# A change to a kernel

A Trainium2 kernel in Tile for eight cores. Each change is traced through the code before it is run; then its result is given, and at the end why.

## The inputs

From the reference program:

~~~python
kernel_name = 'mk_adj_preln_d1_adj_128_044989'
_drawn_inputs = setup_float32
def setup_float32(seed: int = 0):
    np.random.seed(seed)
    _w = jnp.asarray
    def _rec_inputs():
        import jax
        import jax.numpy as jnp
        _gk = jax.random.key(0)
        x = -0.003407 + 1.001 * jax.random.normal(jax.random.fold_in(_gk, 1), (3327, 128), jnp.float32)
        _a = jax.random.bernoulli(jax.random.fold_in(_gk, 2), 0.00240457, (3327, 3327))
        _a = jnp.logical_or(_a, jnp.swapaxes(_a, -1, -2))
        _a = jnp.logical_or(_a, jnp.eye(3327, dtype=bool))
        _af = _a.astype(jnp.float32)
        _af = _af * jax.random.uniform(jax.random.fold_in(_gk, 3), (3327, 3327), jnp.float32, 0.05, 5.06092)
        adj = _af
        return x, adj
    x, adj = _rec_inputs()
    def _L0_gnn_setup():
        import jax, jax.numpy as jnp
        import numpy as np
        N = 1024
        D = 128
        H = 8
        key = jax.random.key(0)
        ks = jax.random.split(key, 7)
        s = (D * H) ** (-0.5)
        return {'x': jax.random.normal(ks[0], (N, D), dtype=jnp.float32), 'spatial_encoding': jax.random.normal(ks[1], (N, N), dtype=jnp.float32), 'edge_encoding': jax.random.normal(ks[2], (N, N), dtype=jnp.float32), 'Wq': jax.random.normal(ks[3], (D * H, D), dtype=jnp.float32) * s, 'Wk': jax.random.normal(ks[4], (D * H, D), dtype=jnp.float32) * s, 'Wv': jax.random.normal(ks[5], (D * H, D), dtype=jnp.float32) * s, 'Wo': jax.random.normal(ks[6], (D, D * H), dtype=jnp.float32) * s}
    _L0_gnn_all = _L0_gnn_setup()
    _L0_gnn_in = {k: v for k, v in _L0_gnn_all.items() if k in ('Wq', 'Wk', 'Wv', 'Wo', )}
    del _L0_gnn_all
    return {
        "x": x,
        "adj": adj,
        "L0_gnn_Wq": _L0_gnn_in["Wq"],
        "L0_gnn_Wk": _L0_gnn_in["Wk"],
        "L0_gnn_Wv": _L0_gnn_in["Wv"],
        "L0_gnn_Wo": _L0_gnn_in["Wo"],
    }
def setup_float32(seed=0):
    import zlib
    import numpy as np
    out = dict(_drawn_inputs(seed))
    spreads = {}
    factors = {'L0_gnn_Wq': 8.0, 'L0_gnn_Wk': 8.0}
    for name, (base, spread) in spreads.items():
        noise = np.random.default_rng([zlib.crc32(name.encode()), seed]).standard_normal(out[name].shape)
        drawn = base * np.exp(spread * noise) if base else spread * noise
        out[name] = jnp.asarray(drawn.astype(out[name].dtype))
    for name, factor in factors.items():
        out[name] = (out[name] * factor).astype(out[name].dtype)
    return out
def setup_inputs():
    return {k: jnp.asarray(v).astype(jnp.bfloat16) for k, v in setup_float32(0).items()}
~~~

## The kernel

This version passes the check below. Parts that the changes do not touch are left out, as marked.

~~~python
import concourse.bass as bass
import concourse.tile as tile
from concourse import mybir
BF = mybir.dt.bfloat16
F32 = mybir.dt.float32
ACTF = mybir.ActivationFunctionType
ALU = mybir.AluOpType
AX = mybir.AxisListType
N = 3327
NP = 3328
D = 128
NB = 26
GN = 4
NQ = NP // GN
J = NQ // 104
CH = 416
NCH = NQ // CH
HL = 64
NQUAD = HL // 4
RT = 13
EB = 11
LIMIT = 60.0
HS = N * 8
TILE = 131072
SEGS = [(4 * q * HS // TILE, min(RT, (4 * (q + 1) * HS + 519) // TILE + 1)) for q in range(NQUAD)]
SCALE = 128.0 ** -0.5
def input_shard_spec():
    return {}
def kernel(tc, ins, outs):
    nc = tc.nc
# ... lines 31 to 33 left out
    def geo(eng):
        pid = eng.partition_id()
        return pid // 4, pid % 4
    hg_s, ng_s = geo(nc.sync)
    hg_g, ng_g = geo(nc.gpsimd)
    from contextlib import ExitStack
    PE, ACT, DVE = mybir.EngineType.PE, mybir.EngineType.Activation, mybir.EngineType.DVE
    with ExitStack() as st0:
        cp = st0.enter_context(tc.sbuf_pool(name="const", bufs=1))
        dp = st0.enter_context(tc.tile_pool(name="dram", bufs=1, space=bass.MemoryType.DRAM))
        st = st0.enter_context(ExitStack())
        ps = st.enter_context(tc.psum_pool(name="ps", bufs=1))
        wp = st.enter_context(tc.sbuf_pool(name="work", bufs=2))
        ap_ = st.enter_context(tc.sbuf_pool(name="apool", bufs=3))
        st_adj = ExitStack()
        adjp = st_adj.enter_context(tc.sbuf_pool(name="adjp", bufs=5))
        ms = st0.enter_context(ExitStack())
        ms.enter_context(tc.manual_schedule(
            engines={PE, ACT, DVE, mybir.EngineType.Pool, mybir.EngineType.SP}))
        def sc_tile(shape, dt):
            return ps.tile(shape, dt, tag="sc", bufs=2, name="sc")
        def misc_tile(shape, dt):
            return ps.tile(shape, dt, tag="misc", bufs=1, name="misc")
        def a_tile():
            return ap_.tile([128, 12, CH], BF, tag="A", name="A")
        seg = [{c: dp.tile([(t1 - t0) * TILE + 40960], BF, name="seg%d%s" % (i, c)) for c in "qkv"}
               for i, (t0, t1) in enumerate(SEGS)]
        full = {c: dp.tile([RT * TILE + 40960], BF, name="full" + c) for c in "qkv"}
        oflat = dp.tile([(RT + 1) * TILE], BF, name="oflat")
        mtab = dp.tile([4], F32, name="mtab")
        xs = cp.tile([128, RT, D], BF, name="xs")
        xsrc = x[bass.ds(hg_s * 1663, RT * 128), :].rearrange("(t p) d -> p t d", p=128)
        wts = {}
        def load_w(c, w):
            wn = wp.tile([128, 8, D], BF, name="wn", bufs=4)
            nc.sync.dma_start(wn[:], w[:, :].rearrange("(p t) d -> p t d", p=128))
            wts[c] = wn
        def load_adj(j, an, pad=-30000.0, fill=False, eng=nc.gpsimd):
            r0 = ng_s * NQ + j
            eng.memset(an[0:104, N:NP], pad)
            if j < J - 1:
                nc.sync.dma_start(an[0:104, 0:N], adj[bass.ds(r0, 104, 8), :])
            else:
                nc.sync.dma_start(an[0:96, 0:N], adj[bass.ds(r0, 96, 8), :])
                nc.sync.dma_start(an[96:103, 0:N], adj[bass.ds(r0 + 96 * 8, 7, 8), :])
                nc.sync.dma_start(an[103:104, 0:N], adj[bass.ds((ng_s * 3327 + 2) // 4 + 831, 1), :])
            if fill:
                nc.sync.dma_start(an[104:112, 0:N], adj[0:8, :])
                nc.sync.dma_start(an[104:112, N:NP], adj[0:8, 0:1])
            return an
        def ad_tile(shape):
            return adjp.tile(shape, BF, tag="ad", name="ad")
# ... lines 86 to 88 left out
        identb = cp.tile([128, 128], BF, name="identb")
        identf = cp.tile([128, 128], F32, name="identf")
        nc.gpsimd.memset(identf[:], 0.0)
        nc.gpsimd.affine_select(out=identf[:], in_=identf[:], compare_op=ALU.not_equal, fill=1.0,
                                base=0, pattern=[[-1, 128]], channel_multiplier=1)
        eps = cp.tile([128, 1], F32, name="eps")
        nc.vector.memset(eps[:], 1e-5)
        nc.vector.tensor_copy(identb[:], identf[:])
        an_pro = [a_tile()[:].rearrange("p a b -> p (a b)") for j in range(3)]
        an_pro.append(wp.tile([128, NB, 128], BF, name="KT")[:].rearrange("p a b -> p (a b)"))
        load_adj(0, an_pro[0])
        load_w("v", Wv)
        load_adj(1, an_pro[1])
        load_adj(2, an_pro[2], fill=True)
        Kp = cp.tile([128, NB, 4, 32], BF, name="Kp")
        Qp = cp.tile([112, J, 4, 32], BF, name="Qp")
        Vp = [cp.tile([128, NB, 4, 32], BF, name="Vp%d" % i) for i in range(2)]
        nc.gpsimd.memset(Kp[:], 0.0)
        nc.gpsimd.memset(Qp[:], 0.0)
        nc.gpsimd.memset(Vp[0][:], 0.0)
        nc.gpsimd.memset(Vp[0][:, :, :, 8:9], 1.0)
        mv = cp.tile([128, RT, 2], F32, name="mv")
        rstd = cp.tile([128, RT, 1], F32, name="rstd")
        hT = cp.tile([128, RT * 128], BF, name="hT")
        def ln_stat(t):
            s6 = wp.tile([128, 6], F32, name="s6")
            nc.vector.bn_stats(s6[:], xs[:, t, :])
            nc.vector.bn_aggr(mv[:, t, :], s6[:])
        def ln_rstd(t0, t1):
            sd = wp.tile([128, RT, 1], F32, name="sd")
            nc.scalar.activation(sd[:, t0:t1, :], mv[:, t0:t1, 1:2], ACTF.Sqrt, bias=eps[:])
            nc.vector.reciprocal(rstd[:, t0:t1, :], sd[:, t0:t1, :])
        def ln_apply(t, h):
            nc.vector.tensor_scalar(h, xs[:, t, :], mv[:, t, 0:1], rstd[:, t, :], ALU.subtract, ALU.mult)
        WT = {}
        side = [0]
        def side_tile(shape, dt):
            side[0] += 1
            return misc_tile(shape, dt) if side[0] % 2 else ps.tile(shape, dt, tag="av", bufs=1, name="avp")
        def prep_w(c):
            pt = side_tile([128, 1024], BF)
            for t in range(8):
                nc.tensor.transpose(pt[:, t * 128:(t + 1) * 128], wts[c][:, t, :], identb[:])
            wt = cp.tile([128, 8, 128], BF, name="WT" + c)
            nc.vector.tensor_copy(wt[:], pt[:].rearrange("d (t p) -> d t p", t=8))
            WT[c] = wt[:].rearrange("d t p -> d p t")
        def store_rows(t, c, sb, which):
            for i, (t0, t1) in enumerate(SEGS):
                if t0 <= t < t1 and i in which:
                    nc.sync.dma_start(seg[i][c][(t - t0) * TILE:(t - t0 + 1) * TILE]
                                      .rearrange("(p f) -> p f", p=128), sb[:])
        def store_full(t, c, sb):
            nc.sync.dma_start(full[c][t * TILE:(t + 1) * TILE].rearrange("(p f) -> p f", p=128), sb[:])
        qk2 = {c: cp.tile([128, 128, 1], F32, name="max2" + c) for c in "qk"}
        for c in "qk":
            nc.gpsimd.memset(qk2[c][:], 0.0)
        def norms(c, sb):
            n2 = wp.tile([128, 128, 1], F32, name="n2", bufs=4)
            for u in range(2):
                sq = wp.tile([128, 64, 8], F32, name="sq", bufs=1)
                v = sb[:, u * 512:(u + 1) * 512].rearrange("p (n c) -> p n c", c=8)
                nc.gpsimd.tensor_tensor(sq[:], v, v, ALU.mult)
                for w in (4, 2):
                    nc.gpsimd.tensor_tensor(sq[:, :, 0:w], sq[:, :, 0:w], sq[:, :, w:2 * w], ALU.add)
                nc.gpsimd.tensor_tensor(n2[:, u * 64:(u + 1) * 64, :], sq[:, :, 0:1], sq[:, :, 1:2], ALU.add)
            return lambda: nc.vector.tensor_tensor(qk2[c][:], qk2[c][:], n2[:], ALU.max)
        def flush_upds():
            for upd in upds:
                upd()
            upds.clear()
            yield "free"
        def project(t, c):
            sb = wp.tile([128, 1024], BF, name="pj", bufs=3)
            for u in range(2):
                pp = misc_tile([128, 512], F32)
                nc.tensor.matmul(pp[:], hT[:, t * 128:(t + 1) * 128], WT[c][:, u * 64:(u + 1) * 64, :],
                                 start=True, stop=True)
                yield "dve"
                nc.vector.tensor_copy(sb[:, u * 512:(u + 1) * 512], pp[:])
                if u == 0:
                    yield "pe"
            store_rows(t, c, sb, range(NQUAD))
            store_full(t, c, sb)
            proj_done.add((t, c))
            if c in "qk":
                upds.append(norms(c, sb))
        proj_done = set((0, c) for c in "kqv")
        def project0(c):
            sb = wp.tile([128, 8, D], BF, name="wn", bufs=4)[:].rearrange("p t d -> p (t d)")
            for u in range(2):
                pp = side_tile([128, 512], F32)
                nc.tensor.matmul(pp[:], hT[:, 0:128], WT[c][:, u * 64:(u + 1) * 64, :], start=True, stop=True)
                (nc.vector.tensor_copy if u == 0 else nc.scalar.copy)(sb[:, u * 512:(u + 1) * 512], pp[:])
            store_rows(0, c, sb, [0])
            return sb
        def store0_rest(c):
            store_rows(0, c, sb0[c], range(1, NQUAD))
        def heads_view(t, base, rows, parts):
            return (t[bass.ds(base, 4 * HS)].rearrange("(a r) -> a r", a=4)[:, 0:rows * 8]
                    .rearrange("a (p f) -> p a f", p=parts))
        class Prep:
            def __init__(self, q):
                self.q = q
                self.base = hg_s * 512 + (4 * q * HS - SEGS[q][0] * TILE)
                self.KT = wp.tile([128, NB, 128], BF, name="KT")
                self.QT = wp.tile([128, J, 112], BF, name="QT")
                self.kn = wp.tile([128, 4, 208], BF, name="kn")
                self.vn = wp.tile([128, 4, 208], BF, name="vn")
                self.qn = wp.tile([104, 4, J * 8], BF, name="qn")
                self.vp = Vp[q % 2]
            def load_kv(self, c, dst):
                for a in range(4):
                    nc.sync.dma_start(dst[:, a, :], seg[self.q][c][bass.ds(self.base + a * HS, NP * 8)]
                                      .rearrange("(p f) -> p f", p=128))
            def load_k(self):
                self.load_kv("k", self.kn)
            def load_q(self):
                nc.sync.dma_start(self.qn[:], heads_view(seg[self.q]["q"], self.base + ng_s * (NQ * 8), NQ, 104))
            def load_v(self):
                self.load_kv("v", self.vn)
            def pads(self):
                nc.gpsimd.tensor_copy(Kp[:, :, :, 0:8], self.kn[:].rearrange("p a (b c) -> p b a c", c=8))
                nc.gpsimd.tensor_copy(Qp[0:104, :, :, 0:8], self.qn[:].rearrange("p a (b c) -> p b a c", c=8))
            def transposes(self):
                nc.sync.dma_start_transpose(self.KT[:], Kp[:].rearrange("p b a c -> p (b a c)"))
                nc.sync.dma_start_transpose(self.QT[:], Qp[:].rearrange("p b a c -> p (b a c)"))
            def transposes_pe(self):
                pt = sc_tile([128, 3, 1024], BF)
                for b in range(24):
                    nc.tensor.transpose(pt[:, b // 8, (b % 8) * 128:(b % 8 + 1) * 128],
                                        Kp[:, b].rearrange("p a c -> p (a c)"), identb[:])
                for g in range(3):
                    nc.vector.tensor_copy(self.KT[:, 8 * g:8 * g + 8, :],
                                          pt[:, g, :].rearrange("p (b k) -> p b k", k=128))
                pt = sc_tile([128, 2, 1024], BF)
                for b in range(24, NB):
                    nc.tensor.transpose(pt[:, 0, (b - 24) * 128:(b - 23) * 128],
                                        Kp[:, b].rearrange("p a c -> p (a c)"), identb[:])
                for j in range(J):
                    nc.tensor.transpose(pt[:, 1, j * 112:(j + 1) * 112],
                                        Qp[:, j].rearrange("p a c -> p (a c)"), identb[0:112, 0:112])
                nc.vector.tensor_copy(self.QT[:], pt[:, 1, 0:J * 112].rearrange("p (j q) -> p j q", q=112))
                nc.vector.tensor_copy(self.KT[:, 24:NB, :], pt[:, 0, 0:256].rearrange("p (b k) -> p b k", k=128))
            def pad_v(self):
                nc.gpsimd.tensor_copy(self.vp[:, :, :, 0:8], self.vn[:].rearrange("p a (b c) -> p b a c", c=8))
        def quad_prep(q):
            p = Prep(q)
            p.load_k()
            p.load_q()
            p.load_v()
            p.pads()
            p.transposes()
            p.pad_v()
            return p.KT, p.QT, p.vp
        E = cp.tile([128, NB, NQ], BF, name="E")
        def early_perm(j):
            anp = ad_tile([112, NB, 128])
            r = 104 if j < 2 else 112
            nc.vector.tensor_copy(anp[0:r], an_pro[j][0:r, 0:NP].rearrange("p (m b) -> p b m", b=NB))
            return anp
        def early_E(j, anp):
            pt = sc_tile([128, 3, 1024], BF)
            for b in range(NB):
                nc.tensor.transpose(pt[:, b // 9, (b % 9) * 104:(b % 9 + 1) * 104], anp[0:104, b, :],
                                    identb[0:104, 0:104])
            for g in range(3):
                nb = min(9, NB - 9 * g)
                nc.scalar.activation(E[:, 9 * g:9 * g + nb, j * 104:(j + 1) * 104],
                                     pt[:, g, 0:nb * 104].rearrange("p (b q) -> p b q", b=nb),
                                     ACTF.Exp, scale=2.0)
        def late_load(j):
            an = load_adj(j, ad_tile([112, NP]), fill=True, eng=nc.vector)
            yield
            anp = ad_tile([112, NB, 128])
            nc.vector.tensor_copy(anp[:], an[:].rearrange("p (m b) -> p b m", b=NB))
            et_load(j, anp)
        def et_load(j, anp):
            ets[j] = ad_tile([128, NB, 112])
            nc.sync.dma_start_transpose(ets[j][:], anp[:].rearrange("p b m -> p (b m)"))
        def late_exp(j, g):
            nb = min(9, NB - g)
            nc.scalar.activation(E[:, g:g + nb, j * 104:(j + 1) * 104], ets[j][:, g:g + nb, 0:104],
                                 ACTF.Exp, scale=2.0)
        late = {2: [lambda: next(lgen[4], 0)], 6: [lambda: next(lgen[5], 0)], 7: [lambda: next(lgen[6])],
                15: [lambda: next(lgen[6], 0), lambda: next(lgen[7])], 22: [lambda: next(lgen[7], 0)]}
        for j, i0 in ((3, 1), (4, 13), (5, 17), (6, 23), (7, 31)):
            for n in range(3):
                late.setdefault(i0 + n, []).append(lambda j=j, n=n: late_exp(j, 9 * n))
        h01 = wp.tile([128, 2, D], BF, name="h01", bufs=1)
        ln_stat(0)
        ln_stat(1)
        ln_rstd(0, 2)
        for t in range(2):
            ln_apply(t, h01[:, t, :])
        pt0 = sc_tile([128, 256], BF)
        for t in range(2):
            nc.tensor.transpose(pt0[:, t * 128:(t + 1) * 128], h01[:, t, :], identb[:])
        nc.vector.tensor_scalar_max(hT[:, 0:256], pt0[:], 0.0)
        prep_w("k")
        prep_w("q")
        sb0 = {"k": project0("k")}
        sb0["q"] = project0("q")
        load_adj(3, an_pro[3], fill=True)
        anp0 = early_perm(0)
        p0 = Prep(0)
        p0.load_k()
        p0.load_q()
        early_E(0, anp0)
        anp1 = early_perm(1)
        anp2 = early_perm(2)
        prep_w("v")
        early_E(1, anp1)
        ets = {}
        et_load(2, anp2)
        anp3 = early_perm(3)
        sb0["v"] = project0("v")
        p0.pads()
        et_load(3, anp3)
        p0.load_v()
        p0.transposes_pe()
        upds = [norms(c, sb0[c]) for c in "qk"]
        for g in range(0, NB, 9):
            late_exp(2, g)
        p0.pad_v()
        prepped = p0.KT, p0.QT, p0.vp
        lgen = {j: late_load(j) for j in range(4, J)}
        next(lgen[4])
        next(lgen[5])
        zt = cp.tile([128, 256], BF, name="zt")
        nc.vector.memset(zt[:], 0.0)
# ... lines 319 to 327 left out
        wo_n = wp.tile([128, 8, 128], BF, name="wn", bufs=4)
        nc.sync.dma_start(wo_n[:], Wo[:, :].rearrange("p (t k) -> p t k", t=8))
        m4 = cp.tile([1, 4], F32, name="m4")
        nc.gpsimd.memset(m4[:], 1.0)
        nc.gpsimd.memset(m4[:, 3:4], 0.0)
        qmask = cp.tile([104, J], F32, name="qmask")
        nc.gpsimd.memset(qmask[:], 1.0)
        def setup_rest():
            nc.gpsimd.dma_start(mtab[:].rearrange("(o f) -> o f", o=1), m4[:])
            nc.gpsimd.dma_start(qmask[103:104, J - 1:J], mtab[bass.ds(ng_g, 1)].rearrange("(o f) -> o f", o=1))
            for t in range(RT + 1):
                nc.gpsimd.dma_start(oflat[t * TILE:(t + 1) * TILE].rearrange("(p r f) -> p r f", p=128, f=256),
                                    zt[:].unsqueeze(1).broadcast_to([128, 4, 256]))
                yield
            for c in "qkv":
                store_full(0, c, sb0[c])
                yield
        def prep_wo():
            pt = misc_tile([128, 1024], BF)
            for t in range(8):
                nc.tensor.transpose(pt[:, t * 128:(t + 1) * 128], wo_n[:, t, :], identb[:])
                if t % 4 == 3:
                    yield "pe" if t == 3 else "dve"
            nc.vector.tensor_copy(WTo[:], pt[:].rearrange("p (t d) -> p t d", t=8))
        WTo = cp.tile([128, 8, 128], BF, name="WTo")
        ysend = cp.tile([128, EB * 128 + 8], BF, name="ysend")
        ylast = cp.tile([128, RT - EB, 128], BF, name="ylast")
        groups = []
        for q in range(NQUAD):
            for c in range(NCH):
                for m0 in range(0, NB, 3):
                    nm = min(3, NB - m0)
                    for g0 in range(0, 4 * nm, 3):
                        groups.append((q, c, m0, nm, g0, min(3, 4 * nm - g0)))
        osbs = {}
        stored = set()
        ydone = set()
        tail = every11 = None
        def finish_unit(q, c, avp):
            avs = wp.tile([128, CH], F32, name="avs")
            nc.vector.tensor_copy(avs[:], avp[:])
            yield "pe"
            pt = misc_tile([104, 4, 128], F32)
            for s in range(2):
                nc.tensor.transpose(pt[:, s, :], avs[:, s * 104:(s + 1) * 104], identf[:])
            yield "pe"
            for s in range(2, 4):
                nc.tensor.transpose(pt[:, s, :], avs[:, s * 104:(s + 1) * 104], identf[:])
            yield "dve"
            osb = osbs[q]
            pv = pt[:].rearrange("p s (a c) -> p s a c", a=4)
            rec = wp.tile([104, 4, 4, 1], F32, name="rec")
            nc.vector.reciprocal(rec[:], pv[:, :, :, 8:9])
            nc.vector.tensor_tensor(rec[:], rec[:],
                                    qmask[:, 4 * c:4 * c + 4].unsqueeze(2).unsqueeze(3).broadcast_to([104, 4, 4, 1]),
                                    ALU.mult)
            nc.vector.tensor_tensor(osb[:, :, 4 * c:4 * c + 4, :].rearrange("p a j c -> p j a c"),
                                    pv[:, :, :, 0:8], rec[:].broadcast_to([104, 4, 4, 8]), ALU.mult)
            if c == NCH - 1:
                eng, hg, ng = (nc.sync, hg_s, ng_s) if q >= NQUAD - 2 else (nc.gpsimd, hg_g, ng_g)
                eng.dma_start(heads_view(oflat, hg * 512 + 4 * q * HS + ng * (NQ * 8), NQ, 104),
                              osb[:].rearrange("p a j c -> p a (j c)"))
                stored.add(q)
        def proj_out(k, last=False):
            OT = wp.tile([128, 8, 128], BF, name="OT")
            src = oflat[k * TILE:(k + 1) * TILE].rearrange("(p f) -> p f", p=128)
            if last:
                O = wp.tile([128, 1024], BF, name="O", bufs=1)
                nc.sync.dma_start(O[:], src)
                yield "wait"
                yield "pe"
                pt = misc_tile([128, 1024], BF)
                for t in range(8):
                    nc.tensor.transpose(pt[:, t * 128:(t + 1) * 128], O[:, t * 128:(t + 1) * 128], identb[:])
                    if t == 3:
                        yield "pe"
                yield "dve"
                nc.vector.tensor_copy(OT[:], pt[:].rearrange("p (t r) -> p t r", t=8))
            else:
                nc.sync.dma_start_transpose(OT[:], src)
                yield "wait"
            yield "pe"
            py = misc_tile([128, 128], F32)
            for t in range(8):
                nc.tensor.matmul(py[:], OT[:, t, :], WTo[:, t, :], start=(t == 0), stop=(t == 7))
                if t == 3:
                    yield "pe"
            yield "dve"
            nc.vector.tensor_copy(ysend[:, k * 128:(k + 1) * 128] if k < EB else ylast[:, k - EB, :], py[:])
            ydone.add(k)
        def hT_rest():
# ... lines 419 to 424 left out
            hall = wp.tile([128, RT - 2, D], BF, name="hall", bufs=1)
# ... lines 426 to 433 left out
        amax = cp.tile([128, 4 * J], F32, name="amax")
        nc.gpsimd.memset(amax[:], 0.0)
        ftab = dp.tile([384], F32, name="ftab")
        nc.gpsimd.memset(ysend[:, EB * 128:], 0.0)
        def adj_stat(j):
            an = load_adj(j, ad_tile([112, NP]), pad=0.0)
            yield "wait"
            for n in range(4):
                yield "slow"
                nc.vector.tensor_reduce(amax[0:104, 4 * j + n:4 * j + n + 1], an[0:104, 832 * n:832 * (n + 1)],
                                        AX.X, ALU.max, apply_absolute_value=True)
        def make_flag():
            st3 = cp.tile([128, 3], F32, name="st3")
# ... lines 447 to 451 left out
            row = wp.tile([128, 64, 8], F32, name="sq", bufs=1)[0:1].rearrange("o a b -> o (a b)")[:, 0:384]
            nc.gpsimd.dma_start(row, ftab[:].rearrange("(o f) -> o f", o=1))
            yield "wait"
            m3 = cp.tile([1, 3, 1], F32, name="m3")
            nc.vector.tensor_reduce(m3[:, :, 0], row.rearrange("o (p f) -> o f p", f=3), AX.X, ALU.max)
            lim = cp.tile([1, 1], F32, name="lim")
# ... lines 458 to 461 left out
            qk = cp.tile([1, 1], F32, name="qk")
# ... lines 463 to 467 left out
        def early_exchange():
            st_adj.close()
            fp = st.enter_context(tc.sbuf_pool(name="fin", bufs=1))
            every = fp.tile([128, 8, EB * 128 + 8], BF, name="every")
            with tc.collective(replica_groups=[list(range(8))], shared_outs=[every[:]], sems=1) as cc:
                (recv,) = cc.sems
                cc.remote_dma_broadcast_einops(every[:], ysend[:], remote_sem=recv, repeat="R p f -> S p R f")
                cc.wait_inc(recv, 16, acquire=[every[:]])
            ev = every[:, :, 0:EB * 128].rearrange("p r (k d) -> p r k d", d=128)
            xr = fp.tile([128, 2, EB, 128], BF, name="xr")
            xb = fp.tile([128, 2, 2, 128], BF, name="xb")
            for hg in range(2):
                r0 = 1663 * hg
                nc.sync.dma_start(xr[:, hg], x[r0:r0 + EB * 128, :].rearrange("(t p) d -> p t d", p=128))
                nc.sync.dma_start(xb[:, hg], x[r0 + EB * 128:r0 + RT * 128, :].rearrange("(t p) d -> p t d", p=128))
            e0 = fp.tile([128, 4, 128], F32, name="acc", bufs=1)[0:1, 0, :]
            nc.gpsimd.tensor_tensor(e0, ev[0:1, 4, 0, :], ev[0:1, 5, 0, :], ALU.add)
            nc.gpsimd.tensor_tensor(e0, e0, ev[0:1, 6, 0, :], ALU.add)
            nc.gpsimd.tensor_tensor(e0, e0, ev[0:1, 7, 0, :], ALU.add)
            e127 = fp.tile([128, 128], F32, name="e127")
            nc.gpsimd.memset(e127[:], 0.0)
            nc.gpsimd.dma_start(e127[127:128, :], e0)
            for hg in range(2):
                for k0 in range(0, EB, 4):
                    kn_ = min(4, EB - k0)
                    acc = fp.tile([128, 4, 128], F32, name="acc", bufs=1)[:, 0:kn_, :]
                    xk = xr[:, hg, k0:k0 + kn_, :]
                    nc.gpsimd.tensor_tensor(acc, xk, ev[:, 4 * hg, k0:k0 + kn_, :], ALU.add)
                    for r in range(1, 4):
                        nc.gpsimd.tensor_tensor(xk if r == 3 else acc, acc, ev[:, 4 * hg + r, k0:k0 + kn_, :], ALU.add)
            x12 = fp.tile([128, 2, 2, 128], F32, name="x12")
            nc.gpsimd.tensor_copy(x12[:], xb[:])
            nc.gpsimd.tensor_tensor(x12[:, 0, 1, :], x12[:, 0, 1, :], e127[:], ALU.add)
            return fp, xr, x12, every
        def swap(k):
            ev2 = tail[0].tile([128, 8, 128], BF, name="every%d" % k)
            with tc.collective(replica_groups=[list(range(8))], shared_outs=[ev2[:]], sems=1) as cc:
                (recv,) = cc.sems
                cc.remote_dma_broadcast_einops(ev2[:], ylast[:, k - EB, :], remote_sem=recv, repeat="R p f -> S p R f")
                cc.wait_inc(recv, 16, acquire=[ev2[:]])
            return ev2
        def sum_tile(k, ev2, bg):
            for hg in range(2):
                if bg:
                    yield "pe"
                pt = (misc_tile([128, 128], F32) if bg or hg else
                      ps.tile([128, 128], F32, tag="av", bufs=1, name="avp"))
                for r in range(4):
                    nc.tensor.matmul(pt[:], identb[:], ev2[:, 4 * hg + r, :], start=(r == 0), stop=(r == 3))
                if bg:
                    yield "dve"
                f2 = wp.tile([128, 128], BF, name="fin2")
                nc.vector.tensor_tensor(f2[:], tail[2][:, hg, k - EB, :], pt[:], ALU.add)
                r0 = 1663 * hg + k * 128
                (nc.scalar if hg and not bg else nc.sync).dma_start(out[r0:r0 + 128, :], f2[:])
            yield "free"
        def early_out(xr):
            nc.sync.dma_start(out[0:EB * 128, :].rearrange("(t p) d -> p t d", p=128), xr[:, 0])
            nc.sync.dma_start(out[1664:1791, :], xr[1:128, 1, 0, :])
            nc.sync.dma_start(out[1791:1663 + EB * 128, :].rearrange("(t p) d -> p t d", p=128), xr[:, 1, 1:])
# ... lines 528 to 534 left out
            def __init__(self, gen, ready=0):
                self.gen, self.need, self.ready = gen, "pe", ready
        def run_one(i, pe_ok, force=False):
            cur = state["cur"]
            if fin and (cur is None or cur.need in ("wait", "free", "slow", "hold")):
                if cur is not None:
                    (waiting if cur.need == "wait" else lane).appendleft(cur)
                cur = state["cur"] = fin.popleft()
            if cur is not None and cur.need == "wait" and cur.ready > i and not force:
                waiting.append(cur)
                cur = state["cur"] = None
            if cur is None:
                if waiting and (waiting[0].ready <= i or force or not lane):
                    cur = waiting.popleft()
                elif lane:
                    cur = lane.popleft()
                else:
                    return
                if not isinstance(cur, Task):
                    cur = Task(cur)
                state["cur"] = cur
            if not force and (i < max(cur.ready, state["gap"]) or (cur.need in ("pe", "slow") and not pe_ok)):
                return
            try:
                prev = cur.need
                cur.need = next(cur.gen)
                if prev == "pe" and cur.need == "dve":
                    cur.need = next(cur.gen)
                    prev = "dve"
                cur.ready = i + (8 if cur.need in ("wait", "hold") else 2 if cur.need == "brief" else 3 if cur.need == "slow" else 1)
            except StopIteration:
                state["cur"] = None
                prev = "dve"
            if prev == "dve":
                state["gap"] = i + 3
        def run_two(i):
            if state["cur2"] is None:
                if not lane2:
                    return
                state["cur2"] = lane2.popleft()
            if i < state["ready2"]:
                return
            try:
                next(state["cur2"])
                state["ready2"] = i + 3
            except StopIteration:
                state["cur2"] = None
        def drain_lane(i, upto=None):
            while (state["cur"] is not None or lane or fin or waiting) and (upto is None or not upto <= proj_done):
                run_one(i, True, True)
        pend_mul, pend_av = deque(), deque()
        done_k = 0
        A = avp = None
        ops = {0: prepped}
        LAG = 5
        def emit_av(q, c, m, Atile, ml, av_t):
            vp = ops[q][2]
            for a in range(4):
                nc.tensor.matmul(av_t[32 * a:32 * a + 32, :], vp[:, m, a, :], Atile[:, 4 * ml + a, :],
                                 start=(m == 0), stop=(m == NB - 1), tile_position=(0, 32 * a))
        def emit_mul(i, args):
            q, c, m, Atile, ml, _ = args
            Am = Atile[:, 4 * ml:4 * ml + 4, :]
            nc.vector.tensor_tensor(Am, Am, E[:, m:m + 1, c * CH:c * CH + CH].broadcast_to([128, 4, CH]), ALU.mult)
            pend_av.append((i, args))
        for i, (q, c, m0, nm, g0, gn) in enumerate(groups):
            if m0 == 0 and g0 == 0:
                avp = ps.tile([128, CH], F32, tag="av", bufs=1, name="avp")
                if c == 0:
                    osbs[q] = wp.tile([104, 4, J, 8], BF, name="osb")
                    if q:
                        lane.append(flush_upds())
                    if q == 0:
                        for cc in "kqv":
                            lane.append(project(1, cc))
                        lane.append(flush_upds())
                    if 0 < q < RT - 2:
                        for cc in "kqv":
                            lane.append(project(q + 2, cc))
                    if 2 <= q < 2 + J:
                        lane.append(adj_stat(q - 2))
                    if q == 12:
                        lane.append(make_flag())
                    if q == 0:
                        lane.append(hT_rest())
                        for cc in "kqv":
                            lane.append(project(2, cc))
                        lane.append(prep_wo())
                        lane2.append(setup_rest())
                elif q + 1 < NQUAD:
                    drain_lane(i, {(t, cc) for t in range(*SEGS[q + 1]) for cc in "kqv"})
                    ops[q + 1] = quad_prep(q + 1)
            while done_k < RT - 1 and (TILE * (done_k + 1) - 1) // (4 * HS) in stored:
                lane.append(proj_out(done_k, q >= NQUAD - 2))
                done_k += 1
            if q == NQUAD - 1 and tail is None and (len(ydone) >= EB or c == 1):
                if c == 1:
                    drain_lane(i)
                tail = early_exchange()
            if q == NQUAD - 1 and tail is not None and every11 is None and EB in ydone:
                every11 = swap(EB)
            if q == NQUAD - 1 and c == 1 and m0 == 21 and g0 == 0:
                lane.append(sum_tile(EB, every11, True))
            if q == NQUAD - 1 and c == 1 and m0 == 18 and g0 == 0:
                early_out(tail[1])
                anyf = cp.tile([1, 1], F32, name="anyf")
                nc.vector.tensor_reduce(anyf[:], tail[3][0:1, :, EB * 128], AX.X, ALU.max)
                anyi = cp.tile([1, 1], mybir.dt.int32, name="anyi")
                nc.vector.tensor_copy(anyi[:], anyf[:])
            if g0 == 0:
                A = a_tile()
            KT, QT, _ = ops[q]
            sc = sc_tile([128, 3, 512], F32)
            for s in range(gn):
                m, a = m0 + (g0 + s) // 4, (g0 + s) % 4
                nc.tensor.matmul(sc[:, s, 0:CH], KT[32 * a:32 * a + 32, m, :],
                                 QT[32 * a:32 * a + 32, 4 * c:4 * c + 4, 0:104], start=True, stop=True)
            nc.scalar.activation(A[:, g0:g0 + gn, :], sc[:, 0:gn, 0:CH], ACTF.Exp, scale=SCALE)
            for f in late.pop(i, []):
                f()
            if i > 42:
                run_two(i)
            had_av = False
            while pend_av and pend_av[0][0] <= i - LAG:
                _, args = pend_av.popleft()
                emit_av(*args)
                had_av = True
                if args[2] == NB - 1:
                    f = finish_unit(args[0], args[1], args[5])
                    next(f)
                    fin.append(Task(f, i + 3))
            run_one(i, not had_av)
            while pend_mul:
                emit_mul(i - 1, pend_mul.popleft())
            for ml in range(nm if i >= len(groups) - 3 else 0):
                b0, b1 = max(g0, 4 * ml), min(g0 + gn, 4 * ml + 4)
                if b0 < b1:
                    m = m0 + ml
                    nc.vector.tensor_tensor(A[:, b0:b1, :], A[:, b0:b1, :],
                                            E[:, m:m + 1, c * CH:c * CH + CH].broadcast_to([128, b1 - b0, CH]),
                                            ALU.mult)
                    if b1 == 4 * ml + 4:
                        pend_av.append((i, (q, c, m, A, ml, avp)))
            for ml in range(nm if i < len(groups) - 3 else 0):
                if g0 <= 4 * ml + 3 < g0 + gn:
                    pend_mul.append((q, c, m0 + ml, A, ml, avp))
        while pend_mul:
            emit_mul(i, pend_mul.popleft())
        while pend_av:
            _, args = pend_av.popleft()
            emit_av(*args)
        drain_lane(i)
        for _ in finish_unit(NQUAD - 1, NCH - 1, avp):
            pass
        while done_k < RT:
            for _ in proj_out(done_k, True):
                pass
            done_k += 1
        every2 = swap(RT - 1)
        for _ in sum_tile(RT - 1, every2, False):
            pass
# ... lines 696 to 698 left out
        with tc.If(unsafe > 0):
            with ExitStack() as fst:
                fs = fst.enter_context(tc.sbuf_pool(name="fsb", bufs=1))
                fps = fst.enter_context(tc.psum_pool(name="fps", bufs=2))
                KT = fs.tile([128, NB, 128], BF, name="fKT")
                QT = fs.tile([128, J, 104], BF, name="fQT")
                vp = Vp[0]
                def turn(dst, srcs):
                    for b0 in range(0, len(srcs), 8):
                        part = srcs[b0:b0 + 8]
                        rows = part[0].shape[0]
                        pt = fps.tile([128, 8, 128], BF, name="ft")
                        for n, sb in enumerate(part):
                            nc.tensor.transpose(pt[:, n, 0:rows], sb, identb[0:rows, 0:rows])
                        nc.vector.tensor_copy(dst[:, b0:b0 + len(part), :], pt[:, 0:len(part), 0:rows])
                with tc.For_i(0, NQUAD, 1) as iq:
                    base = hg_s * 512 + iq * (4 * HS)
                    kn = fs.tile([128, 4, 208], BF, name="fkn")
                    vn = fs.tile([128, 4, 208], BF, name="fvn")
                    qn = fs.tile([104, 4, J * 8], BF, name="fqn")
                    for a in range(4):
                        for c, dst in (("k", kn), ("v", vn)):
                            nc.sync.dma_start(dst[:, a, :], full[c][bass.ds(base + a * HS, NP * 8)]
                                              .rearrange("(p f) -> p f", p=128))
                    nc.sync.dma_start(qn[:], heads_view(full["q"], base + ng_s * (NQ * 8), NQ, 104))
                    nc.vector.tensor_copy(Kp[:, :, :, 0:8], kn[:].rearrange("p a (b c) -> p b a c", c=8))
                    nc.vector.tensor_copy(Qp[0:104, :, :, 0:8], qn[:].rearrange("p a (b c) -> p b a c", c=8))
                    nc.vector.tensor_copy(vp[:, :, :, 0:8], vn[:].rearrange("p a (b c) -> p b a c", c=8))
                    turn(KT, [Kp[:, b].rearrange("p a c -> p (a c)") for b in range(NB)])
                    turn(QT, [Qp[0:104, j].rearrange("p a c -> p (a c)") for j in range(J)])
                    osb = fs.tile([104, 4, J, 8], BF, name="fosb")
                    for j in range(J):
                        an = load_adj(j, fs.tile([112, NP], BF, name="fan"))
                        anp = an[0:104].rearrange("p (m b) -> p b m", b=NB)
                        for a in range(4):
                            S = fs.tile([104, NB, 128], F32, name="fS")
                            for b0 in range(0, NB, 4):
                                n = min(4, NB - b0)
                                pt = fps.tile([104, 4, 128], F32, name="fs")
                                nc.tensor.matmul(pt[:, 0:n, :], QT[32 * a:32 * a + 32, j, :],
                                                 KT[32 * a:32 * a + 32, b0:b0 + n, :], start=True, stop=True)
                                nc.vector.scalar_tensor_tensor(S[:, b0:b0 + n, :], pt[:, 0:n, :], SCALE / 2,
                                                               anp[:, b0:b0 + n, :], ALU.mult, ALU.add)
                            mx = fs.tile([104, 1], F32, name="fmx")
                            nc.vector.tensor_reduce(mx[:], S[:], AX.XY, ALU.max)
                            nc.vector.tensor_scalar(mx[:], mx[:], -2.0, None, ALU.mult)
                            P = fs.tile([104, NB, 128], BF, name="fP")
                            nc.scalar.activation(P[:], S[:], ACTF.Exp, bias=mx[:], scale=2.0)
                            PT = fs.tile([128, NB, 104], BF, name="fPT")
                            turn(PT, [P[:, b, :] for b in range(NB)])
                            po = fps.tile([104, 16], F32, name="fo")
                            for b in range(NB):
                                nc.tensor.matmul(po[:, 0:9], PT[:, b, :], vp[:, b, a, 0:9],
                                                 start=(b == 0), stop=(b == NB - 1))
                            rc = fs.tile([104, 1], F32, name="frc")
# ... lines 754 to 758 left out
                fy = fs.tile([128, RT, 128], BF, name="fy")
                for k in range(RT):
                    O = fs.tile([128, 1024], BF, name="fO")
                    nc.sync.dma_start(O[:], oflat[k * TILE:(k + 1) * TILE].rearrange("(p f) -> p f", p=128))
                    OT = fs.tile([128, 8, 128], BF, name="fOT")
                    turn(OT, [O[:, t * 128:(t + 1) * 128] for t in range(8)])
                    py = fps.tile([128, 128], F32, name="fo")
                    for t in range(8):
                        nc.tensor.matmul(py[:], OT[:, t, :], WTo[:, t, :], start=(t == 0), stop=(t == 7))
                    nc.vector.tensor_copy(fy[:, k, :], py[:])
                fev = fs.tile([128, 8, RT * 128], BF, name="fev")
# ... lines 770 to 775 left out
                ed = fs.tile([1, 4, 128], BF, name="fed")
                nc.sync.dma_start(ed[:], ev[127:128, 0:4, RT - 1, :])
                for hg in range(2):
                    r0 = 1663 * hg
                    xf = fs.tile([128, RT, 128], BF, name="fx")
                    nc.sync.dma_start(xf[:], x[r0:r0 + RT * 128, :].rearrange("(t p) d -> p t d", p=128))
                    acc = fs.tile([128, RT, 128], F32, name="facc")
# ... lines 783 to 788 left out
                    fo = fs.tile([128, RT, 128], BF, name="fout%d" % hg)
# ... lines 790 to 796 left out
~~~

## The check

Each version is built for the chip and then run in the instruction-level simulator with its race detector on. The run must end, and the outputs must be finite and agree with the reference within bounds. A version can fail by a data race, a semaphore race, a deadlock, NaN or inf, wrong values, a read of memory that it has not written, or a refusal by the build. The simulator fills memory that was never written with NaN and refuses most reads of bytes that still belong to an earlier tile. Tile gives a tile its slot at its first write; tiles of one tag take their slots in the order in which the code first writes them, while other ready work may be reordered; a deadlock over slots is found when the kernel is built.

## Change 1, to the kernel above

~~~diff
--- before.py
+++ after.py
@@ -99,7 +99,6 @@
         load_adj(0, an_pro[0])
         load_w("v", Wv)
         load_adj(1, an_pro[1])
-        load_adj(2, an_pro[2], fill=True)
         Kp = cp.tile([128, NB, 4, 32], BF, name="Kp")
         Qp = cp.tile([112, J, 4, 32], BF, name="Qp")
         Vp = [cp.tile([128, NB, 4, 32], BF, name="Vp%d" % i) for i in range(2)]
@@ -121,14 +120,14 @@
         def ln_apply(t, h):
             nc.vector.tensor_scalar(h, xs[:, t, :], mv[:, t, 0:1], rstd[:, t, :], ALU.subtract, ALU.mult)
         WT = {}
-        side = [0]
-        def side_tile(shape, dt):
-            side[0] += 1
-            return misc_tile(shape, dt) if side[0] % 2 else ps.tile(shape, dt, tag="av", bufs=1, name="avp")
-        def prep_w(c):
-            pt = side_tile([128, 1024], BF)
+        def av_tile(shape, dt):
+            return ps.tile(shape, dt, tag="av", bufs=1, name="avp")
+        def turn_w(c, tile_fn):
+            pt = tile_fn([128, 1024], BF)
             for t in range(8):
                 nc.tensor.transpose(pt[:, t * 128:(t + 1) * 128], wts[c][:, t, :], identb[:])
+            return pt
+        def copy_w(c, pt):
             wt = cp.tile([128, 8, 128], BF, name="WT" + c)
             nc.vector.tensor_copy(wt[:], pt[:].rearrange("d (t p) -> d t p", t=8))
             WT[c] = wt[:].rearrange("d t p -> d p t")
@@ -176,10 +175,9 @@
         def project0(c):
             sb = wp.tile([128, 8, D], BF, name="wn", bufs=4)[:].rearrange("p t d -> p (t d)")
             for u in range(2):
-                pp = side_tile([128, 512], F32)
+                pp = (misc_tile if u else av_tile)([128, 512], F32)
                 nc.tensor.matmul(pp[:], hT[:, 0:128], WT[c][:, u * 64:(u + 1) * 64, :], start=True, stop=True)
                 (nc.vector.tensor_copy if u == 0 else nc.scalar.copy)(sb[:, u * 512:(u + 1) * 512], pp[:])
-            store_rows(0, c, sb, [0])
             return sb
         def store0_rest(c):
             store_rows(0, c, sb0[c], range(1, NQUAD))
@@ -212,23 +210,28 @@
             def transposes(self):
                 nc.sync.dma_start_transpose(self.KT[:], Kp[:].rearrange("p b a c -> p (b a c)"))
                 nc.sync.dma_start_transpose(self.QT[:], Qp[:].rearrange("p b a c -> p (b a c)"))
+            def turn_k(self, dst, b0, b1):
+                for b in range(b0, b1):
+                    nc.tensor.transpose(dst[:, (b - b0) * 128:(b - b0 + 1) * 128],
+                                        Kp[:, b].rearrange("p a c -> p (a c)"), identb[:])
+            def copy_k(self, src, b0, b1):
+                nc.vector.tensor_copy(self.KT[:, b0:b1, :],
+                                      src[:, 0:(b1 - b0) * 128].rearrange("p (b k) -> p b k", k=128))
             def transposes_pe(self):
-                pt = sc_tile([128, 3, 1024], BF)
-                for b in range(24):
-                    nc.tensor.transpose(pt[:, b // 8, (b % 8) * 128:(b % 8 + 1) * 128],
-                                        Kp[:, b].rearrange("p a c -> p (a c)"), identb[:])
-                for g in range(3):
-                    nc.vector.tensor_copy(self.KT[:, 8 * g:8 * g + 8, :],
-                                          pt[:, g, :].rearrange("p (b k) -> p b k", k=128))
-                pt = sc_tile([128, 2, 1024], BF)
-                for b in range(24, NB):
-                    nc.tensor.transpose(pt[:, 0, (b - 24) * 128:(b - 23) * 128],
-                                        Kp[:, b].rearrange("p a c -> p (a c)"), identb[:])
+                pt = self.pt = sc_tile([128, 3, 1024], BF)
+                self.turn_k(pt[:, 0], 0, 8)
                 for j in range(J):
                     nc.tensor.transpose(pt[:, 1, j * 112:(j + 1) * 112],
                                         Qp[:, j].rearrange("p a c -> p (a c)"), identb[0:112, 0:112])
+                self.copy_k(pt[:, 0], 0, 8)
                 nc.vector.tensor_copy(self.QT[:], pt[:, 1, 0:J * 112].rearrange("p (j q) -> p j q", q=112))
-                nc.vector.tensor_copy(self.KT[:, 24:NB, :], pt[:, 0, 0:256].rearrange("p (b k) -> p b k", k=128))
+            def transposes_rest(self):
+                self.turn_k(self.pt[:, 2], 24, NB)
+                for b0, tile_fn in ((8, misc_tile), (16, av_tile)):
+                    p2 = tile_fn([128, 1024], BF)
+                    self.turn_k(p2, b0, b0 + 8)
+                    self.copy_k(p2, b0, b0 + 8)
+                self.copy_k(self.pt[:, 2], 24, NB)
             def pad_v(self):
                 nc.gpsimd.tensor_copy(self.vp[:, :, :, 0:8], self.vn[:].rearrange("p a (b c) -> p b a c", c=8))
         def quad_prep(q):
@@ -269,9 +272,9 @@
             nb = min(9, NB - g)
             nc.scalar.activation(E[:, g:g + nb, j * 104:(j + 1) * 104], ets[j][:, g:g + nb, 0:104],
                                  ACTF.Exp, scale=2.0)
-        late = {2: [lambda: next(lgen[4], 0)], 6: [lambda: next(lgen[5], 0)], 7: [lambda: next(lgen[6])],
+        late = {1: [lambda: next(lgen[4], 0)], 6: [lambda: next(lgen[5], 0)], 7: [lambda: next(lgen[6])],
                 15: [lambda: next(lgen[6], 0), lambda: next(lgen[7])], 22: [lambda: next(lgen[7], 0)]}
-        for j, i0 in ((3, 1), (4, 13), (5, 17), (6, 23), (7, 31)):
+        for j, i0 in ((2, 1), (3, 5), (4, 13), (5, 17), (6, 23), (7, 31)):
             for n in range(3):
                 late.setdefault(i0 + n, []).append(lambda j=j, n=n: late_exp(j, 9 * n))
         h01 = wp.tile([128, 2, D], BF, name="h01", bufs=1)
@@ -280,35 +283,40 @@
         ln_rstd(0, 2)
         for t in range(2):
             ln_apply(t, h01[:, t, :])
+        ptk = turn_w("k", misc_tile)
         pt0 = sc_tile([128, 256], BF)
         for t in range(2):
             nc.tensor.transpose(pt0[:, t * 128:(t + 1) * 128], h01[:, t, :], identb[:])
+        copy_w("k", ptk)
         nc.vector.tensor_scalar_max(hT[:, 0:256], pt0[:], 0.0)
-        prep_w("k")
-        prep_w("q")
+        ptq = turn_w("q", sc_tile)
         sb0 = {"k": project0("k")}
+        store_rows(0, "k", sb0["k"], [0])
+        copy_w("q", ptq)
         sb0["q"] = project0("q")
-        load_adj(3, an_pro[3], fill=True)
-        anp0 = early_perm(0)
+        store_rows(0, "q", sb0["q"], [0])
+        load_adj(2, an_pro[2], fill=True)
         p0 = Prep(0)
         p0.load_k()
         p0.load_q()
+        copy_w("v", turn_w("v", sc_tile))
+        sb0["v"] = project0("v")
+        store_rows(0, "v", sb0["v"], [0])
+        load_adj(3, an_pro[3], fill=True)
+        anp0 = early_perm(0)
         early_E(0, anp0)
         anp1 = early_perm(1)
+        early_E(1, anp1)
         anp2 = early_perm(2)
-        prep_w("v")
-        early_E(1, anp1)
         ets = {}
         et_load(2, anp2)
+        p0.load_v()
+        p0.pads()
+        p0.transposes_pe()
         anp3 = early_perm(3)
-        sb0["v"] = project0("v")
-        p0.pads()
         et_load(3, anp3)
-        p0.load_v()
-        p0.transposes_pe()
+        p0.transposes_rest()
         upds = [norms(c, sb0[c]) for c in "qk"]
-        for g in range(0, NB, 9):
-            late_exp(2, g)
         p0.pad_v()
         prepped = p0.KT, p0.QT, p0.vp
         lgen = {j: late_load(j) for j in range(4, J)}
@@ -633,7 +641,7 @@
                 tail = early_exchange()
             if q == NQUAD - 1 and tail is not None and every11 is None and EB in ydone:
                 every11 = swap(EB)
-            if q == NQUAD - 1 and c == 1 and m0 == 21 and g0 == 0:
+            if q == NQUAD - 1 and c == 1 and m0 == 15 and g0 == 0:
                 lane.append(sum_tile(EB, every11, True))
             if q == NQUAD - 1 and c == 1 and m0 == 18 and g0 == 0:
                 early_out(tail[1])
@@ -655,7 +663,7 @@
             if i > 42:
                 run_two(i)
             had_av = False
-            while pend_av and pend_av[0][0] <= i - LAG:
+            while pend_av and pend_av[0][0] <= i - (LAG + 2 if i < 35 else LAG):
                 _, args = pend_av.popleft()
                 emit_av(*args)
                 had_av = True
@@ -664,8 +672,8 @@
                     next(f)
                     fin.append(Task(f, i + 3))
             run_one(i, not had_av)
-            while pend_mul:
-                emit_mul(i - 1, pend_mul.popleft())
+            while pend_mul and i > 5:
+                emit_mul(*pend_mul.popleft())
             for ml in range(nm if i >= len(groups) - 3 else 0):
                 b0, b1 = max(g0, 4 * ml), min(g0 + gn, 4 * ml + 4)
                 if b0 < b1:
@@ -677,15 +685,15 @@
                         pend_av.append((i, (q, c, m, A, ml, avp)))
             for ml in range(nm if i < len(groups) - 3 else 0):
                 if g0 <= 4 * ml + 3 < g0 + gn:
-                    pend_mul.append((q, c, m0 + ml, A, ml, avp))
+                    pend_mul.append((i, (q, c, m0 + ml, A, ml, avp)))
         while pend_mul:
-            emit_mul(i, pend_mul.popleft())
+            emit_mul(*pend_mul.popleft())
         while pend_av:
             _, args = pend_av.popleft()
             emit_av(*args)
-        drain_lane(i)
         for _ in finish_unit(NQUAD - 1, NCH - 1, avp):
             pass
+        drain_lane(i)
         while done_k < RT:
             for _ in proj_out(done_k, True):
                 pass
~~~

### Trace

1. Hunks in order.
   - `load_adj(2, an_pro[2], fill=True)` moves later (tag A).
   - `prep_w` splits into `turn_w`/`copy_w`; the misc/av alternation becomes an explicit choice.
   - `project0` takes av for u=0 and misc for u=1; its `store_rows` moves to the caller.
   - `transposes_pe` does K blocks 0-7 and Q; `transposes_rest` does 24-25, 8-15 and 16-23 through `self.pt`, misc and av.
   - The `late` table shifts: `lgen[4]` to 1, j=2 to 1-3, j=3 to 5-7.
   - The prologue is reordered.
   - `sum_tile(EB)` is queued at m0=15 instead of 21.
   - The AV lag is 7 below i=35; multiplies are held until i=6; the `pend_mul` entry carries its own i.
   - The last `finish_unit` precedes `drain_lane`.

2. PSUM in the prologue. sc has two slots of three banks, misc and av one each: 8 banks, unchanged. `ptk` takes misc and `pt0` an sc slot. DVE then runs `copy_w("k", ptk)` and the hT write, which free both. `ptq` takes the other sc slot. `project0("k")` writes av, then misc, whose previous reader `copy_w("k")` stands earlier. `copy_w("q", ptq)` precedes `project0("q")`, so `WT["q"]` exists. The v weights use a freed sc slot. Nothing waits on a later instruction of its own queue.

3. The split K transposes. Does `self.pt` hold its slot across something needing two? Between the halves stand only `early_perm(3)` and `et_load(3)`, with no sc tile. In the rest, misc was last read by the ACT copy of v's u=1 and av by the DVE copy of u=0, both earlier. Coverage of KT: 0-8, 24-26, 8-16, 16-24, which is all 26. Each block of eight is 8 x 128 x 2 = 2048 bytes, one bank. QT uses 8 x 112 = 896 columns of `pt[:, 1]`. `copy_k(self.pt[:, 2], 24, NB)` reads 256 columns, those written. All bytes read are written first.

4. Tags wn and KT. wn has four slots: three weights, then sb k, q, v, then `wo_n`. sb k takes the fourth; sb q takes a slot whose `turn_w` is done; sb v follows the v transposes; `wo_n` takes the last weight's slot. KT: `an_pro[3]` is first written by `load_adj(3)`, `p0.KT` later in `copy_k`; two slots suffice, and `early_perm(3)` reads `an_pro[3]` with its own slot intact.

5. DRAM order. HS = 26616 and `SEGS[0]` is (0, 1), since 106464 + 519 < 131072. `load_k`, `load_q` and `load_v` each follow the `store_rows(0, c, sb0[c], [0])` of the same tensor, and Tile orders the DRAM tile accesses. The farthest element read is 512 + 3 x 26616 + 26624 = 106984, inside tile 0. A bare queue order would not be enough, as the Trainium skill's DMA page says two DMAs through one engine are not ordered, but these are tracked tiles, so the semaphore is generated.

6. Tag ad, five slots: the tightest place. First writes: anp0, anp1, anp2, ets2, anp3, ets3, an4, an5, then at i=1 anp4 and ets4. ets2 now lives until `late_exp(2, 18)` at i=3, yet `next(lgen[4], 0)` runs at i=1. Could anp4's DVE copy wait for an exp traced later? Before i=1, anp0 and anp1 are released by the PE transposes and anp2 by its DMA; ets3, an4 and an5 take those three. Live: ets2, ets3, an4, an5, and anp3's slot, freed once the ets3 transpose completes. anp4 takes that slot. Its copy is the last read of an4, so ets4 takes an4's. No wait points forward, given allocation from free slots.

7. Tag ad, later. At i=6, live are ets3, ets4 and an5; ets2 (i=3) and anp4 are free, so anp5 and ets5 fit. At i=7, an6 takes the slot of an5 or anp5, while ets3 lives on to `late_exp(3, 18)`. At i=15 live are ets4, ets5, an6: anp6 and ets6 fit, then an7 uses a freed one. It never needs a sixth.

8. E before its use. Multiplies of c=0 read columns 0-415, j=0..3. Entries: m=0 at i=1, m=1 at 2, m=2 at 3, m=3 at 5. At i=6 all four are emitted, after `late` ran j=3 blocks 0-8 at i=5 and j=2 at 1-3. m=9 is entered at i=13, long after blocks 9-17 at i=6; m=18 likewise after i=7. c=1 needs j=4..7, last written at i=33, and starts at i=35. Closed.

9. A and av slots with lag 7. The tile begun at i=4k has its last entry at 4k+3, AV at 4k+10; its slot is wanted at 4k+12. At the seam, i=35 wants the tile from i=24, whose last AV (entry 27) is emitted at i=34. The tile at i=39 wants the one from 28, whose entry 31 goes at 36. The first AV is at i=8, after the multiply at 6. The c=0 last AV (entry 34) is at i=39, then `next(f)` copies avp; c=1's first AV (entry 36) comes at 41. One av slot suffices.

10. `sum_tile(EB, every11, True)` at m0=15, i = 1085 + 20 = 1105, formerly 1113. Could `every11` still be None? `proj_out(11)` needs q=14 in `stored`: its last AV is at i=1054, and PE steps pass about once in four groups, so stored is near 1062. Then: start about 1066, wait to about 1075, four PE steps to about 1090. If `tail` is None at 1085, `drain_lane(i)` finishes it at once. `swap` follows about 15 groups before 1105. The backlog, with partly hidden generators, is estimated. Output rows 1408-1535 and 3071-3198 do not meet those of `early_out`.

11. The last `finish_unit` before `drain_lane`. Could a suspended task hold misc, so that the transposes wait for a later PE instruction? `proj_out` holds it across a "pe" yield, but task 11 is done before 1105. `finish_unit(15, 0)` is started at 1089 and needs two PE steps, done near 1100. What remains is `sum_tile`, whose "pe" then "dve" are merged by `if prev == "pe" and cur.need == "dve"`, so it yields with no misc tile half used. The store to oflat still precedes `proj_out(12)`.

12. Remaining operands: copies keep their engines, GpSimd touches no PSUM (the Trainium skill's PSUM page forbids it), and crossbar transposes all stay on the sync queue, one stream. `load_adj(2)` still fills rows 104-111 before `early_perm(2)` reads 112. The omitted lines 86-88 are not judged.

13. Weighing: no certain fault found. The riskiest new access is anp4's write at i=1 with ets2 alive, closed by `et_load(3, anp3)` freeing a slot earlier; next is the early `every11`, closed by the margin of about 15 groups. The forecast is a pass, with a slot deadlock as the main alternative.

Verdict before the run: it passes the check (chance of passing: 80 in 100).

### Result

The version passed the check.

## Why change 1 passed

A near version read memory that it had not written, or went out of bounds:

~~~text
concourse.bass_interp.WorkerFailure: Worker process crashed during simulation: 1 (exit code 1), 2 (exit code 1), 3 (exit code 1), 4 (exit code 1), 5 (exit code 1), 6 (exit code 1), 7 (exit code 1), 8 (exit code 1)
Worker 1 raised RuntimeError: Attempt to read data for sbuf tensor E_210 (id: 26) accessed memory that's partially uninitialized
(The other workers' errors are in this exception's `raised`, and on stderr.)
~~~

From that version to this one:

~~~diff
--- before.py
+++ after.py
@@ -673,6 +673,6 @@
                     fin.append(Task(f, i + 3))
             run_one(i, not had_av)
-            while pend_mul:
-                emit_mul(i - 1, pend_mul.popleft())
+            while pend_mul and i > 5:
+                emit_mul(*pend_mul.popleft())
             for ml in range(nm if i >= len(groups) - 3 else 0):
                 b0, b1 = max(g0, 4 * ml), min(g0 + gn, 4 * ml + 4)
@@ -686,7 +686,7 @@
             for ml in range(nm if i < len(groups) - 3 else 0):
                 if g0 <= 4 * ml + 3 < g0 + gn:
-                    pend_mul.append((q, c, m0 + ml, A, ml, avp))
+                    pend_mul.append((i, (q, c, m0 + ml, A, ml, avp)))
         while pend_mul:
-            emit_mul(i, pend_mul.popleft())
+            emit_mul(*pend_mul.popleft())
         while pend_av:
             _, args = pend_av.popleft()
~~~

The tightest place is the first multiplies' read of `E`. For c=0, `emit_mul` reads `E[:, m:m + 1, c * CH:c * CH + CH]`, columns 0-415, so j=0 to 3. Change 1 moves `late_exp(3, ...)` from groups 1-3 to 5-7 and j=2 from the prologue to groups 1-3. The entries for m=0, 1, 2 are queued at i=1, 2, 3.

The near version empties `pend_mul` one group later, at i=2, 3, 4. Columns 312-415, which j=3 writes for blocks 0-8 only at i=5, are still empty then. That fits its message: a partly uninitialized read of `E_210`. The message names the tensor, not the instruction; in the printed code the multiplies are the only readers of `E`, and the first of them is m=0 at i=2.

`while pend_mul and i > 5:` holds m=0 to 2 until i=6, after j=3 wrote blocks 0-8; m=3, queued at i=5, is emitted at i=6 in both versions. Blocks 9-17 and 18-25 follow at i=6 and 7, before their entries at i=13 and 25. The stored `i` keeps the first AV at i=8.

The deciding rule, from the code's order and the message: a read written ahead of its producer does not wait for it, and finds unwritten bytes if nothing wrote them earlier. In the old kernel j=2 was done in the prologue and j=3 block 0 at i=1, before the multiply at i=2. What a chip does is not run.

The trace in hindsight. The forecast was right. Step 8 decided it: it counts the entries at i=1, 2, 3, 5, their emission at i=6 and j=3's blocks 0-8 at i=5, which is the real protection. Step 13 ranks other places as riskier, though the near version fell exactly at step 8's read.

One slip, in step 5: "The farthest element read is 512 + 3 x 26616 + 26624 = 106984"; that is the exclusive end, and the farthest index is 106983, still in tile 0.

Step 4's three weights rest partly on left-out lines, as only `load_w("v", Wv)` is printed. Step 10's arrival of `every11` is an estimate. The pass settles that doubt and the slot doubts of steps 6 and 7 for the build and the simulator.

To carry over. When a change delays the producers of a buffer's columns in a hand-ordered loop, list the group at which each column range is written and the group at which each consumer is emitted, and check that the consumers' hold covers the latest producer they read.
